# A change to a kernel

A Trainium2 kernel in Tile. Each change is traced through the code before it is run; then its result is given, and at the end why.

## The kernel

This version passes the check below. Parts that the changes do not touch are left out, as marked.

~~~python
from contextlib import ExitStack, nullcontext
import concourse.bass as bass
import concourse.tile as tile
from concourse import mybir
from concourse._compat import with_exitstack
from concourse.masks import make_identity
F32 = mybir.dt.float32
I32 = mybir.dt.int32
AF = mybir.ActivationFunctionType
ALU = mybir.AluOpType
AX = mybir.AxisListType
PSUM = bass.MemoryType.PSUM
P = 128
EPS = 1e-5
NOWHERE = 1 << 20
@with_exitstack
def kernel_body(
    ctx: ExitStack,
    tc: tile.TileContext,
    x: bass.AP,
    context: bass.AP,
    g_xattn: bass.AP,
# ... lines 23 to 32 left out
):
    nc = tc.nc
    B, L, D = x.shape
    M = context.shape[1]
    H, _, DK = w_qs.shape
    E, _, F = w1.shape
    assert (D, M, DK, H % 2, F % P) == (256, 64, 64, 0, 0)
    T = 4
    G = T * P
    NG = B * L // G
    GB = L // G
    NP = H // 2
    NC = D // P
    NF = F // P
    N = B * L
    S = 2 * P
    NS = (2 * N + E * (S - 1)) // S
    SPARE = NS - 2 * N // S
    HG = NG // 2
    NA = -(-(2 * HG * G - E * (S - 1)) // S)
    NB = NS - NA
    SIXES, FIVES = 6, 5
    NW = SIXES + FIVES
    OFTEN, RARELY = 20, 22
    HALF = P // 2
    SPAN = N + 6 * HALF
    BEHIND = 12 * S
    Q = 32
    RW = D + 8
    const = ctx.enter_context(tc.tile_pool(name="const", bufs=1))
    blocks = ctx.enter_context(tc.tile_pool(name="blocks", bufs=1))
    shares = {"group": 8, "weight": 7, "hidden": 2}
    soft = ctx.enter_context(tc.tile_pool(name="soft", bufs=2))
    npool = ctx.enter_context(tc.tile_pool(name="n", bufs=3))
    rows = ctx.enter_context(tc.tile_pool(name="rows", bufs=2))
    work = ctx.enter_context(tc.tile_pool(name="work", bufs=3))
    routed = ctx.enter_context(tc.tile_pool(name="routed", bufs=6))
    small = ctx.enter_context(tc.tile_pool(name="small", bufs=3))
    ps2 = ctx.enter_context(tc.tile_pool(name="ps2", bufs=2, space=PSUM))
    ps1 = ctx.enter_context(tc.tile_pool(name="ps1", bufs=4, space=PSUM))
    def block(shape, name, share):
        return blocks.tile(shape, F32, tag=share, bufs=shares[share], name=name)
    def bank(name, spare=False):
        if spare:
            return ps2.tile([P, 2, 512], F32, tag="ps2", name=name)[:, 0]
        return ps1.tile([P, 512], F32, tag="ps1", name=name)
    xf = x.rearrange("b l d -> (b l) d").rearrange("(g t p) d -> g p t d", p=P, t=T)
    of = out.rearrange("b l d -> (b l) d").rearrange("(g t p) d -> g p t d", p=P, t=T)
    ctx_sb = soft.tile([P, NC, D], F32, tag="pr", name="ctx_sb")
# ... lines 82 to 84 left out
    dram = ctx.enter_context(tc.tile_pool(name="dram", bufs=1, space=bass.MemoryType.DRAM))
    table_rows = E * SPAN + BEHIND
    table = dram.tile([table_rows, RW], F32, tag="table", name="table")
    outf = out.rearrange("b l d -> (b l) d")
    kept = [const.tile([P, T * RW], F32, tag=f"x{g}", name=f"x{g}") for g in range(NG)]
# ... lines 90 to 93 left out
    def later(load):
        for first in first_loads:
            tc.add_manual_dep(
                load.ins,
                first.ins.name,
                mybir.DependencyInfo(mybir.DependencyClass.Sync, mybir.DependencyReason.DATA),
                reason="in turn",
            )
        return load
    def load_heads(w, name, queues, share, heads_of):
        t = block([P, NC, H, DK], name, share)
        def load(heads):
            return [
                later(
                    queue.dma_start(
                        t[:, c, heads], w[heads, c * P : (c + 1) * P, :].rearrange("h p k -> p h k")
                    )
                )
                for c, queue in enumerate(queues)
            ]
# ... lines 114 to 118 left out
    wk, _ = next(load_wk)
# ... lines 120 to 128 left out
    ((wv, _),) = load_heads(w_vs, "wv", (nc.sync, nc.sync), "hidden", [slice(0, H)])
    bias = const.tile([P, D], F32, tag="bias", name="bias")
    nc.sync.dma_start(bias, b_proj.partition_broadcast(P))
    tg = const.tile([P, 2], F32, tag="tg", name="tg")
    nc.sync.dma_start(tg[:, 0:1], g_xattn.partition_broadcast(P))
    nc.sync.dma_start(tg[:, 1:2], g_ffn.partition_broadcast(P))
    W = P // T
    gw = const.tile([P, NC, W], F32, tag="gw", name="gw")
# ... lines 137 to 145 left out
    ident = const.tile([P, P], F32, tag="ident", name="ident")
# ... lines 147 to 149 left out
    eps = const.tile([P, 1], F32, tag="eps", name="eps")
    nc.vector.memset(eps, EPS)
    power = const.tile([P, 1], F32, tag="power", name="power")
    nc.vector.memset(power, -0.5)
    before = const.tile([P, E, E], F32, tag="before", name="before")
# ... lines 155 to 157 left out
    earlier = const.tile([P, P], F32, tag="earlier", name="earlier")
# ... lines 159 to 162 left out
    ones = const.tile([P, P], F32, tag="ones", name="ones")
    nc.gpsimd.memset(ones, 1.0)
    start_row = const.tile([P, E], F32, tag="start_row", name="start_row")
    nc.gpsimd.iota(start_row, pattern=[[SPAN, E]], base=0, channel_multiplier=0, allow_small_or_imprecise_dtypes=True)
    token = const.tile([P, N // P], I32, tag="token", name="token")
    nc.gpsimd.iota(token, pattern=[[P, N // P]], base=0, channel_multiplier=1)
    edge = const.tile([1, N // HALF + 1], F32, tag="edge", name="edge")
    nc.gpsimd.iota(edge, pattern=[[HALF, N // HALF + 1]], base=0, channel_multiplier=0, allow_small_or_imprecise_dtypes=True)
    slot_no = const.tile([1, NB], F32, tag="slot_no", name="slot_no")
    nc.gpsimd.iota(slot_no, pattern=[[1, NB]], base=0, channel_multiplier=0, allow_small_or_imprecise_dtypes=True)
    next_expert = const.tile([1, 3 * E], F32, tag="next_expert", name="next_expert")
# ... lines 174 to 176 left out
    second_half = const.tile([P, 1], I32, tag="second_half", name="second_half")
    nc.gpsimd.memset(second_half, 0)
    nc.gpsimd.memset(second_half[HALF:], 1)
    taken = const.tile([P, E], F32, tag="taken", name="taken")
# ... lines 181 to 186 left out
    empty = const.tile([P, RW], F32, tag="empty", name="empty")
# ... lines 188 to 191 left out
    def apart(tensor, dma, part=None, behind=()):
        writers = [writer for name in behind for writer in written[name]]
        tc.declare_no_dep(dma.ins, group=tensor, keep=writers, reason="different rows")
        tc.add_to_no_dep_group(tensor, dma.ins)
        for writer in writers:
            tc.add_manual_dep(
# ... lines 198 to 204 left out
    def clear(i, n):
        r = table_rows // P // n
        apart(
            "table",
            nc.sync.dma_start(
                table.rearrange("(i p r) w -> i p r w", p=P, r=r)[i],
                empty.unsqueeze(1).to_broadcast([P, r, RW]),
            ),
            "cleared",
        )
    def pinned(instruction, pin=True):
        if pin:
            tc.keep_in_program_order(instruction)
    def ln_stats(groups, name):
        n = len(groups) * T
        mv = small.tile([P, n, 2], F32, tag="mv", name=f"mv_{name}")
        for i in range(n):
            st = small.tile([P, 6], F32, tag="st", name=f"st_{name}_{i}")
# ... lines 223 to 225 left out
        rstd = small.tile([P, n, 1], F32, tag="rstd", name=f"rstd_{name}")
# ... lines 227 to 233 left out
    def ln_norm(g, stats, name):
        mv, rstd = stats[g]
        nT[g] = npool.tile([P, NC, G], F32, tag="nT", name=f"nT_{name}_{g}")
        first = g == 0 and name == "a"
# ... lines 238 to 240 left out
        elif first:
            keep = npool.tile([P, T, D], F32, tag="nT", name=f"keep_{name}_{g}")
        pt = [bank(f"pt_{name}_{g}_{c}", first) for c in range(NC)]
        for t in range(T):
            xn = keep[:, t, :] if keep is not None else work.tile([P, D], F32, tag="xn", name=f"xn_{name}_{g}_{t}")
# ... lines 246 to 258 left out
    def add_bias(g):
        nc.gpsimd.tensor_tensor(
            xg[g], xg[g], bias.unsqueeze(1).to_broadcast([P, T, D]), ALU.add
        )
    def transposed_context():
# ... lines 264 to 272 left out
        ctxT = npool.tile([P, NC, B * M], F32, tag="nT", name="ctxT")
# ... lines 274 to 290 left out
    def place_keys(p0, pk):
        pkv = pk.rearrange("p i (b m) -> p b i m", m=M)
        for j in range(2):
            rows = slice(j * DK, (j + 1) * DK)
            for h, to in enumerate(keys_of):
                to = to[rows, :, p0 : p0 + 2, j * M : (j + 1) * M]
                of = pkv[rows, h * B // 2 : (h + 1) * B // 2]
                copy = nc.vector.tensor_copy if j else nc.scalar.copy
                pinned(copy(to, of))
    def values(ctxT):
        n = 512 // P
        for b0 in range(0, B, 2):
            for p0 in range(0, NP, n):
# ... lines 304 to 321 left out
                yield
    def halves(name, share="group"):
        return [block([P, NP // 2, G], f"{name}_{i}", share) for i in range(2)]
    def of_pair(t, p):
        return t[p // (NP // 2)][:, p % (NP // 2), :]
# ... lines 327 to 340 left out
    def probabilities(g, t, qT):
        sc = ps2.tile([P, NP // 2, 2, 2, M], F32, tag="ps2", name=f"sc_{g}_{t}")
# ... lines 343 to 351 left out
        mx = small.tile([P, H], F32, tag="mx", name=f"mx_{g}_{t}")
        nc.vector.tensor_reduce(mx, scv, AX.X, ALU.max)
        pr = soft.tile([P, H, M], F32, tag="pr", name=f"pr_{g}_{t}")
        nc.vector.tensor_tensor(
            pr, scv, mx.unsqueeze(2).to_broadcast([P, H, M]), ALU.subtract
        )
        nc.scalar.activation(pr, pr, AF.Exp)
        sm = small.tile([P, H], F32, tag="sm", name=f"sm_{g}_{t}")
        nc.vector.tensor_reduce(sm, pr, AX.X, ALU.add)
        inverse = nc.vector.reciprocal(sm, sm)
        newest[:] = [
            nc.gpsimd.tensor_tensor(pr, pr, sm.unsqueeze(2).to_broadcast([P, H, M]), ALU.mult).ins,
            inverse.ins,
        ]
        return pr
    def transpose_probabilities(g, t, pr, aT):
        prv = pr.rearrange("p (i j) m -> p i (j m)", j=2)
        n = 512 // P
        for p0 in range(0, NP, n):
            pt = bank(f"pa_{g}_{t}_{p0}")
            for i in range(n):
                nc.tensor.transpose(pt[:, i * P : (i + 1) * P], prv[:, p0 + i, :], ident)
            nc.scalar.copy(
                aT[p0 // n][:, :, t * P : (t + 1) * P], pt.rearrange("p (i q) -> p i q", i=n)
            )
    def attend(g, pairs, qT, aT):
        for q in range(pairs[0] // 2, pairs[-1] // 2 + 1):
            po = [bank(f"po_{g}_{2 * q + j}") for j in range(2)]
            for r in range(2):
                for j in range(2):
                    half = slice(j * M, (j + 1) * M)
                    i = q * 2 + r
                    nc.tensor.matmul(
                        po[j][r * DK : (r + 1) * DK],
                        vs[half, g // GB, i, :],
                        of_pair(aT, i)[half],
                        start=True,
                        stop=True,
                    )
            for j in range(2):
                own = of_pair(qT, 2 * q + j)
                nc.vector.tensor_tensor(own, po[j], own, ALU.mult)
    def project(g, qT, t0):
        pp = bank(f"pp_{g}_{t0}").rearrange("p (t d) -> p t d", d=D)
        for i in range(2):
            t = t0 + i
            for p in range(NP):
                nc.tensor.matmul(
                    pp[:, i, :],
                    of_pair(qT, p)[:, t * P : (t + 1) * P],
# ... lines 402 to 408 left out
    R = GB * T
    def scores_of(shape, name):
        return small.tile([P] + shape, F32, tag=name.split("_")[0], bufs=1, name=name)
    def logits(g, lg):
        pl = bank(f"pl_{g}")[:, :P]
        for c in range(NC):
            for t in range(T):
                nc.tensor.matmul(
                    pl[t * W : (t + 1) * W],
                    gw[:, c, :],
                    nT[g][:, c, t * P : (t + 1) * P],
                    start=(c == 0),
                    stop=(c == NC - 1),
                )
        lT = work.tile([P, D], F32, tag="xn", name=f"lT_{g}")[:, :P]
        nc.vector.tensor_copy(lT, pl)
        pt = bank(f"pl_t_{g}")[:, :P]
        nc.tensor.transpose(pt, lT, ident)
        first = g % GB * T
        nc.vector.tensor_copy(
            lg[:, first : first + T], pt.rearrange("p (t w) -> p t w", w=W)[:, :, :E]
        )
    def route(lg, name):
        cmp = soft.tile([P, 2, R, E, E], F32, tag="pr", name=f"cmp_{name}")
        ahead, same = cmp[:, 0], cmp[:, 1]
        shape = [P, R, E, E]
        other = lg.unsqueeze(2).to_broadcast(shape)
        own = lg.unsqueeze(3).to_broadcast(shape)
        nc.vector.tensor_tensor(ahead, other, own, ALU.is_gt)
        nc.vector.tensor_tensor(same, other, own, ALU.is_equal)
        nc.vector.tensor_tensor(same, same, before.unsqueeze(1).to_broadcast(shape), ALU.mult)
        nc.vector.tensor_tensor(ahead, ahead, same, ALU.add)
        rank = scores_of([R, E], f"rank_{name}")
# ... lines 442 to 449 left out
        nc.vector.tensor_reduce(top, lg, AX.X, ALU.max)
        nc.vector.tensor_tensor(lg, lg, top.unsqueeze(2).to_broadcast([P, R, E]), ALU.subtract)
        nc.scalar.activation(lg, lg, AF.Exp)
        nc.vector.tensor_tensor(lg, lg, chosen, ALU.mult)
# ... lines 454 to 456 left out
        nc.vector.tensor_scalar(tot, tot, tg[:, 1:2], None, ALU.mult)
        weight = scores_of([R, E], f"weight_{name}")
        nc.vector.tensor_tensor(
            weight, lg, tot.unsqueeze(2).to_broadcast([P, R, E]), ALU.mult
        )
        return rank, weight, chosen, prior
    def place(groups, routing, name):
        rank, weight, chosen, prior = routing
        pr = bank(f"prow_{name}")[:, : R * E]
        nc.tensor.matmul(pr, earlier, chosen.rearrange("p t e -> p (t e)"), start=True, stop=False)
        nc.tensor.matmul(pr, ones, prior.rearrange("p t e -> p (t e)"), start=False, stop=True)
        row = scores_of([R, E], f"row_{name}")
        nc.vector.tensor_tensor(
            row,
            pr.rearrange("p (t e) -> p t e", e=E),
            start_row.unsqueeze(1).to_broadcast([P, R, E]),
            ALU.add,
        )
        of_choice = soft.tile([P, 2, 2, R, E], F32, tag="pr", name=f"of_choice_{name}")
        for k in range(2):
            nc.vector.scalar_tensor_tensor(of_choice[:, k, 0], rank, float(k), row, ALU.is_equal, ALU.mult)
            nc.vector.scalar_tensor_tensor(of_choice[:, k, 1], rank, float(k), weight, ALU.is_equal, ALU.mult)
        found = small.tile([P, 2, 2, R], F32, tag="found", bufs=1, name=f"found_{name}")
        nc.vector.tensor_reduce(found, of_choice, AX.X, ALU.add)
        to_row = routed.tile([P, 2, R], I32, tag="to_row", bufs=B, name=f"to_row_{name}")
# ... lines 482 to 486 left out
    def weigh(groups, places):
        _, found = places
        for i, g in enumerate(groups):
            for k in range(2):
                w = (D + 3, 0)[k]
                nc.vector.tensor_copy(
                    wider_rows[g][:, :, w : w + 1], found[:, k, 1, i * T : (i + 1) * T].unsqueeze(2)
                )
    def enter(groups, places, k, tiles):
        to_row, _ = places
# ... lines 497 to 509 left out
    def counts(name):
        pn = bank(f"pn_{name}")[:, :E]
        nc.tensor.matmul(pn, ones, taken, start=True, stop=True)
        count = const.tile([1, E], F32, tag=f"count_{name}", name=f"count_{name}")
        nc.vector.tensor_copy(count, pn[0:1, :])
        return count
    def edges_past(count, step, n, op, name, lowest=0):
        e = count.shape[1]
        full = soft.tile([1, e, n], F32, tag="pr", name=f"full_{name}")
        nc.vector.tensor_tensor(
            full,
            count.unsqueeze(2).to_broadcast([1, e, n]),
            edge[:, lowest : lowest + (n - 1) * step + 1 : step].unsqueeze(1).to_broadcast([1, e, n]),
            op,
        )
        past = const.tile([1, e], F32, tag=f"past_{name}", name=f"past_{name}")
        nc.vector.tensor_reduce(past, full, AX.X, ALU.add)
        return past
    def sum_before(slots, name):
        terms = soft.tile([1, E, E], F32, tag="pr", name=f"terms_{name}")
        nc.vector.tensor_tensor(
            terms, before[0:1], slots.unsqueeze(1).to_broadcast([1, E, E]), ALU.mult
        )
        total = const.tile([1, E], F32, tag=f"total_{name}", name=f"total_{name}")
        nc.vector.tensor_reduce(total, terms, AX.X, ALU.add)
        return total
    def vector(shape, name):
        return const.tile([1] + shape, F32, tag=name, name=name)
    def units_past(of, end, name):
        n, e = of.shape[1], end.shape[1]
        past = soft.tile([1, n, e], F32, tag="pr", name=f"behind_{name}")
        nc.vector.tensor_tensor(
            past,
            of.unsqueeze(2).to_broadcast([1, n, e]),
            end.unsqueeze(1).to_broadcast([1, n, e]),
            ALU.is_ge,
        )
        return past
    def sum_of_past(past, steps, out, name):
        n, e = past.shape[1:]
        terms = soft.tile([1, n, e], F32, tag="pr", name=f"steps_{name}")
        nc.vector.tensor_tensor(terms, past, steps.unsqueeze(1).to_broadcast([1, n, e]), ALU.mult)
        nc.vector.tensor_reduce(out, terms, AX.X, ALU.add)
    def early_table():
        count = counts("a")
        nc.vector.tensor_scalar(count, count, -float(S), None, ALU.add)
        slots = edges_past(count, 4, N // S, ALU.is_ge, "a")
        left = sum_before(slots, "a")
        nc.vector.tensor_scalar(left, left, -1.0, float(NA), ALU.mult, ALU.add)
        nc.vector.tensor_scalar(left, left, 0.0, None, ALU.max)
        nc.vector.tensor_tensor(slots, slots, left, ALU.min)
        end = sum_before(slots, "end_a")
        nc.vector.tensor_tensor(end, end, slots, ALU.add)
        skip = vector([E], "skip_a")
        nc.vector.tensor_scalar(skip, slots, -float(S), float(SPAN), ALU.mult, ALU.add)
        past = units_past(slot_no[:, :NA], end, "a")
        where = vector([2, NA], "where_a")
        nc.vector.tensor_reduce(where[:, 0], past, AX.X, ALU.add)
        nc.vector.tensor_scalar(where[:, 0], where[:, 0], float(E - 1), None, ALU.min)
        sum_of_past(past, skip, where[:, 1], "skip_a")
        nc.vector.scalar_tensor_tensor(
            where[:, 1], slot_no[:, :NA], float(S), where[:, 1], ALU.mult, ALU.add
        )
        table = const.tile([1, 2, NA], I32, tag="table_a", name="table_a")
        nc.vector.tensor_copy(table, where)
        return table, slots
    def late_table(done):
        count = counts("b")
        v = nc.vector
        def total(of, name):
            out = vector([1], name)
            v.tensor_reduce(out, of, AX.X, ALU.add)
            return out
        def granted(wanted, limit, name):
            given = sum_before(wanted, name)
            v.tensor_scalar(given, given, -1.0, limit, ALU.mult, ALU.add)
            v.scalar_tensor_tensor(given, given, 0.0, wanted, ALU.max, ALU.min)
            return given
        extra = edges_past(count, 1, N // HALF, ALU.is_gt, "halves")
        scaled = vector([E], "scaled")
        v.tensor_scalar(scaled, extra, float(HALF), None, ALU.mult)
        fours = edges_past(scaled, 4, N // S, ALU.is_ge, "fours", 4)
        v.scalar_tensor_tensor(extra, fours, -4.0, extra, ALU.mult, ALU.add)
        v.tensor_tensor(fours, fours, done, ALU.subtract)
        wanted = vector([E], "wanted")
        v.scalar_tensor_tensor(wanted, fours, -2.0, extra, ALU.mult, ALU.add)
# ... lines 596 to 598 left out
        beyond = total(fours, "beyond")
        v.tensor_scalar(beyond, beyond, -float(OFTEN), None, ALU.add)
        spare = total(extra, "spare")
        room = vector([1], "room")
        v.tensor_scalar(room, spare, -float(HALF), float(HALF * (2 * SIXES + FIVES)), ALU.mult, ALU.add)
        room = edges_past(room, 4, E, ALU.is_ge, "room4", 4)
        v.tensor_tensor(room, room, beyond, ALU.min)
        v.scalar_tensor_tensor(wanted, fours, 2.0, extra, ALU.mult, ALU.subtract)
        v.tensor_scalar(wanted, wanted, 5.5, None, ALU.is_gt)
        fewer = granted(wanted, room, "fewer")
        v.tensor_scalar(spare, spare, -float(2 * SIXES + FIVES), None, ALU.add)
        v.scalar_tensor_tensor(spare, beyond, -1.0, spare, ALU.mult, ALU.min)
        v.tensor_tensor(fours, fours, fewer, ALU.subtract)
        v.scalar_tensor_tensor(extra, fewer, 4.0, extra, ALU.mult, ALU.add)
        v.tensor_scalar(wanted, extra, 3.0, None, ALU.is_equal)
        more = granted(wanted, spare, "more")
        v.tensor_tensor(fours, fours, more, ALU.add)
        v.scalar_tensor_tensor(extra, more, -3.0, extra, ALU.mult, ALU.add)
        v.tensor_scalar(scaled, extra, float(HALF), None, ALU.mult)
        sixes = edges_past(scaled, 2, 4, ALU.is_ge, "sixes", 2)
        fives = vector([E], "fives")
        v.scalar_tensor_tensor(fives, sixes, -2.0, extra, ALU.mult, ALU.add)
        over = total(sixes, "over")
        v.tensor_scalar(over, over, -float(SIXES), None, ALU.add)
        left = total(fives, "left")
        v.tensor_scalar(left, left, -float(FIVES), None, ALU.add)
        v.scalar_tensor_tensor(left, over, -1.0, left, ALU.mult, ALU.min)
        raised = granted(fives, left, "raised")
        v.tensor_tensor(wanted, fours, sixes, ALU.subtract)
        v.tensor_tensor(wanted, wanted, fives, ALU.subtract)
        v.tensor_tensor(wanted, wanted, sixes, ALU.min)
        split = granted(wanted, over, "split")
        v.tensor_tensor(raised, raised, split, ALU.subtract)
        v.tensor_tensor(sixes, sixes, raised, ALU.add)
        v.tensor_tensor(fives, fives, raised, ALU.subtract)
        v.tensor_tensor(fives, fives, split, ALU.add)
        units = vector([3, E], "units")
# ... lines 636 to 638 left out
        v.scalar_tensor_tensor(wanted, units[:, 0], 2.0, units[:, 1], ALU.mult, ALU.add)
        v.tensor_tensor(extra, extra, wanted, ALU.subtract)
        v.scalar_tensor_tensor(fours, extra, 0.0, fours, ALU.is_gt, ALU.add)
        v.scalar_tensor_tensor(fours, extra, 4.0, fours, ALU.is_gt, ALU.add)
        v.tensor_tensor(fours, fours, units[:, 0], ALU.subtract)
        v.tensor_tensor(units[:, 2], fours, units[:, 1], ALU.subtract)
        sizes = (S + 2 * HALF, S + HALF, S)
        start = vector([3 * E + 1], "start")
# ... lines 647 to 653 left out
        skip = vector([3 * E], "skip")
        v.tensor_tensor(skip, start[:, 1:], start[:, : 3 * E], ALU.subtract)
        for k in range(3):
            of = skip[:, k * E : (k + 1) * E]
            v.scalar_tensor_tensor(of, units[:, k], -float(sizes[k]), of, ALU.mult, ALU.add)
        end = vector([3, E], "end")
        for k in range(3):
# ... lines 661 to 664 left out
        in_use = const.tile([1, 1], I32, tag="in_use", name="in_use")
        v.tensor_copy(in_use, end[:, 2, E - 1 :])
        gap = vector([3], "gap")
        v.tensor_tensor(gap[:, 0:1], n_wide, n_six, ALU.subtract)
        v.tensor_scalar(gap[:, 1:2], n_six, -float(SIXES), None, ALU.add)
        v.tensor_scalar(gap[:, 2:3], gap[:, 0:1], float(SIXES), None, ALU.add)
# ... lines 671 to 689 left out
        table = const.tile([1, 3, NB], I32, tag="table_b", name="table_b")
        nc.vector.tensor_copy(table, where)
        return table, in_use
    flat = [t[:, : T * D].rearrange("p (t d) -> p t d", d=D) for t in kept]
    inputs = [flat[g][:, i : i + 2] for i in (0, 2) for g in range(HG - 1)], flat[HG:] + flat[2:HG]
    def places(s):
        late, at = (0, s) if s < NA else (1, s - NA)
        return inputs[late][at % len(inputs[late])][:, : 3 if is_wide(s) else 2]
    issued = []
    def tokens_of(s):
        return HG * G if s < NA else N
    def is_wide(s):
        return NA <= s < NA + NW
    def is_half(s):
        return NA + SIXES <= s < NA + NW
    def number(s, row, top):
        of, i = (tables[0], s) if s < NA else (tables[1], s - NA)
        _, values = nc.values_load_multi_w_load_instructions(
            of[0:1, row, i : i + 1],
            engines=[mybir.EngineType.SP],
            min_val=0,
            max_val=top,
            bass_reorder=False,
        )
        return values[0]
    def behind_loads():
        return tc.issue_after(issued[-1]) if issued else nullcontext()
    def load_tokens(s):
        blocks = 3 if is_wide(s) else 2
        ids = routed.tile([P, 3, 2, 2], F32, tag="ids", name=f"ids_{s}")[:, :blocks]
        xin = places(s)
        parts = [(1, 0, 2), (2, 2, 3)][: blocks - 1]
        behind = ["cleared", "table0"] if s < NA else ["cleared", "table0", "table1"]
        assert entered >= (HG if s < NA else NG) * T * 2
        inq = xin.rearrange("p t (i w) -> p (t i) w", w=D // 4)
        for row, first, last in parts:
            n = HALF if row == 2 and is_half(s) else (last - first) * P
            with behind_loads():
                r = number(s, row, table_rows - n)
            of = table[bass.ds(r, n), :]
            for k, w in enumerate((0, D + 2)):
                for p in range(0, P, min(n, P)):
                    rows_of = slice(p, p + min(n, P))
                    with tc.issue_after(load.ins) if k or p else nullcontext():
                        load = nc.sync.dma_start(
                            ids[rows_of, first:last, k],
                            of[:, w : w + 2].rearrange("(t p) c -> p t c", p=min(n, P)),
                        )
                    apart("table", load, behind=behind)
            for c in range(P // Q):
                with tc.issue_after(load.ins):
                    load = nc.sync.dma_start(
                        inq[c * Q : (c + 1) * Q, first * 4 : first * 4 + n // Q],
                        of[:, 2 + c * (D // 4) : 2 + (c + 1) * (D // 4)].rearrange("(i j) w -> j i w", j=Q),
                    )
                apart("table", load, behind=behind)
            issued[:] = [load.ins]
        return ids, xin
    def load_weights(s):
        with behind_loads():
            e = number(s, 0, E - 1)
        w = s - NA
        share = "weight" if s < NA or w % 2 == 0 else "group"
        a = block([P, NC, F], f"w1_{s}", share)
        nc.sync.dma_start(a, w1[bass.ds(e, 1)].rearrange("o (p c) f -> p (o c) f", p=P))
        b = block([P, NF, D], f"w2_{s}", share)
        issued[:] = [
            nc.sync.dma_start(b, w2[bass.ds(e, 1)].rearrange("o (c p) d -> p (o c) d", p=P)).ins
        ]
        return a, b
    def behind_softmax():
        return tc.issue_after(newest[0]) if newest else nullcontext()
    def behind_sums():
        return tc.issue_after(newest[1]) if newest else nullcontext()
    def transposed(s, xin):
        blocks = xin.shape[1]
        n = S + HALF if is_half(s) else blocks * P
        pool, tag = (rows, "xT") if blocks == 2 else (npool, "nT")
        xT = pool.tile([P, NC, n], F32, tag=tag, name=f"xT_{s}")
        nc.vector.transpose(
            xT.rearrange("p c (i j) -> p i c j", j=Q),
            xin.rearrange("p t (i m c) -> p (t i) c m", c=NC, m=Q)[:, : n // Q],
        )
        return xT
    def hidden(s, a, xT):
        n = xT.shape[2]
        if is_wide(s):
            share = "hidden" if (s - NA) % 2 == 0 else "group"
            hT = [block([P, NF // 2, n], f"hT_{s}_{i}", share) for i in range(2)]
        else:
            hT = [block([P, NF, n], f"hT_{s}", "hidden")]
        per_tile = NF // len(hT)
        step = 4 if attention_ends and not is_wide(s) else 2
        for f0 in range(0, NF, step):
            if not attention_ends:
                ph = bank(f"ph_{s}_{f0}").rearrange("p (i n) -> p i n", i=2)
            elif is_wide(s):
                ph = ps2.tile([P, 2, 512], F32, tag="ps2", name=f"ph_{s}_{f0}")[:, :, :n]
            else:
                ph = ps2.tile([P, step, n], F32, tag="ps2", name=f"ph_{s}_{f0}")
            for i in range(step):
                f = f0 + i
                for c in range(NC):
                    nc.tensor.matmul(
                        ph[:, i, :],
                        a[:, c, f * P : (f + 1) * P],
                        xT[:, c, :],
                        start=(c == 0),
                        stop=(c == NC - 1),
                    )
            f1 = f0 % per_tile
            nc.scalar.activation(hT[f0 // per_tile][:, f1 : f1 + step, :], ph, AF.Silu)
            yield hT
    attention_ends = False
    def by_quarters(s):
        return NA <= s < NA + OFTEN - 2
    def quarter_sums(s, b, hT):
        half = [hT[0][:, : NF // 2], hT[0][:, NF // 2 :]] if len(hT) == 1 else hT
        h = [[half[f][:, :, t * P : (t + 1) * P] for f in range(2)] for t in range(2)]
        w = [[b[:, f * NF // 2 : (f + 1) * NF // 2, d * P : (d + 1) * P] for d in range(2)] for f in range(2)]
        sh = block([P, 4, NF // 2, P], f"sh_{s}", "weight")
        sw = block([P, 4, NF // 2, P], f"sw_{s}", "weight")
        for out_, in0, in1, op in (
            (sh[:, 0], h[1][0], h[1][1], ALU.add),
            (sh[:, 1], sh[:, 0], h[0][0], ALU.subtract),
            (sh[:, 2], h[0][0], h[1][0], ALU.subtract),
            (sh[:, 3], h[0][1], sh[:, 1], ALU.subtract),
            (sw[:, 0], w[0][1], w[0][0], ALU.subtract),
            (sw[:, 1], w[1][1], sw[:, 0], ALU.subtract),
            (sw[:, 2], w[1][1], w[0][1], ALU.subtract),
            (sw[:, 3], w[1][0], sw[:, 1], ALU.subtract),
        ):
            nc.vector.tensor_tensor(out_, in0, in1, op)
        return h, w, sh, sw
    def pair_of_blocks(s, ids, y, sums, scatter):
        h, w, sh, sw = sums
        weight = [ids[:, t, 0, 0:1] for t in range(2)]
        scaled = [work.tile([P, D], F32, tag="xn", name=f"q_{s}_{i}") for i in range(2)]
        plain, other = (t.rearrange("p (t d) -> p t d", d=P) for t in scaled)
        out_of = [[y[:, t, d * P : (d + 1) * P] for d in range(2)] for t in range(2)]
        def product(to, left, right, onto=False):
            for f in range(NF // 2):
                nc.tensor.matmul(
                    to,
                    left[:, f, :],
                    right[:, f, :],
                    start=not onto and f == 0,
                    stop=f == NF // 2 - 1,
                    skip_group_check=onto,
                )
        def weighted(to, of, t, plus):
            nc.vector.scalar_tensor_tensor(to, of, weight[t], plus, ALU.mult, ALU.add)
        q = [bank(f"q_{s}_{i}")[:, :P] for i in range(4)]
        product(q[0], h[0][0], w[0][0])
        for t in range(2):
            nc.scalar.activation(plain[:, t], q[0], AF.Copy, scale=weight[t])
        product(q[1], sh[:, 1], sw[:, 1])
        for t in range(2):
            weighted(plain[:, t], q[1], t, plain[:, t])
        product(q[2], sh[:, 2], sw[:, 2])
        weighted(other[:, 1], q[2], 1, plain[:, 1])
        product(q[3], sh[:, 0], sw[:, 0])
        weighted(out_of[1][1], q[3], 1, other[:, 1])
        yield
        product(q[0], h[0][1], w[1][0], True)
        nc.scalar.activation(out_of[0][0], q[0], AF.Copy, scale=weight[0])
        product(q[2], h[1][1], sw[:, 3], True)
        weighted(out_of[1][0], q[2], 1, plain[:, 1])
        scatter(1)
        product(q[3], sh[:, 3], w[1][1], True)
        weighted(out_of[0][1], q[3], 0, plain[:, 0])
        scatter(0)
        yield
    def combine(s, ids, b, y, hT, sums):
        blocks = ids.shape[1]
        n = tokens_of(s)
        of_rows = ids.bitcast(I32)
# ... lines 867 to 871 left out
            if is_half(s):
                half_row = of_rows[:, 2, 0, 1:2]
                nc.vector.tensor_tensor(half_row, half_row, half_row, ALU.add)
                nc.vector.tensor_tensor(half_row, half_row, second_half, ALU.add)
        behind = [f"slot{s - 1}"] if s else ["out0"]
        if s == NA:
            behind.append("out1")
        gathered = None
        if s == NA + OFTEN - 1:
            gathered = flat[0]
            for t in range(blocks):
                gather = nc.gpsimd.indirect_dma_start(
                    out=gathered[:, t],
                    out_offset=None,
                    in_=outf[:n],
                    in_offset=bass.IndirectOffsetOnAxis(ap=of_rows[:, t, 0, 1:2], axis=0),
                    bounds_check=n - 1,
                    oob_is_err=False,
                )
                apart("out", gather, behind=behind)
        def width(t):
            return D // 2 if t == 2 and is_half(s) else D
        def scatter(t):
            w = width(t)
            rows_of = n * D // w
            with behind_softmax():
                rows_added = nc.gpsimd.indirect_dma_start(
                    out=outf.rearrange("n (h d) -> (n h) d", d=w)[:rows_of],
                    out_offset=bass.IndirectOffsetOnAxis(ap=of_rows[:, t, 0, 1:2], axis=0),
                    in_=y[:, t, :w],
                    in_offset=None,
                    bounds_check=rows_of - 1,
                    oob_is_err=False,
                    compute_op=ALU.bypass if gathered is not None else ALU.add,
                )
            apart("out", rows_added, f"slot{s}", behind=behind)
        def add(t):
            weight = ids[:, t, 0, 0:1]
            if gathered is None:
                nc.vector.tensor_scalar(y[:, t, : width(t)], py[t], weight, None, ALU.mult)
            else:
                nc.vector.scalar_tensor_tensor(y[:, t], py[t], weight, gathered[:, t], ALU.mult, ALU.add)
            scatter(t)
        each = attention_ends
        per_tile = NF // len(hT)
        alone = range(blocks)
        if sums:
            yield from pair_of_blocks(s, ids, y, sums, scatter)
            alone = range(2, blocks)
        if attention_ends:
            py = {t: bank(f"py_{s}_{t}")[:, : width(t)] for t in alone}
        else:
            both = bank(f"py_{s}").rearrange("p (t d) -> p t d", d=D)
            py = [both[:, t, :] for t in range(blocks)]
        for t in alone:
            w = width(t)
            m = P * w // D
            for f in range(NF):
                for i in range(D // w):
                    nc.tensor.matmul(
                        py[t][i * m : (i + 1) * m],
                        hT[f // per_tile][:, f % per_tile, t * P : t * P + m],
                        b[:, f, i * w : (i + 1) * w],
                        start=(f == 0),
                        stop=(f == NF - 1),
                    )
            if each:
                add(t)
            yield
        if not each:
            for t in range(blocks):
                add(t)
    tables = []
    def run_slots(slots):
        ahead = 3
        issued.clear()
        tokens, weights = {}, {}
        def load(s):
            if s in slots:
                weights[s] = load_weights(s)
        def load_next(s):
            if s in slots:
                tokens[s] = load_tokens(s)
        for s in slots[:ahead]:
            load(s)
            load_next(s)
        load_next(slots[0] + ahead)
        yield
        yield
        xT = transposed(slots[0], tokens[slots[0]][1])
        yield
        pending = None
        for s in slots:
            a, b = weights.pop(s)
            ids, xin = tokens.pop(s)
            if s == slots[-1] and pending:
                yield from combine(*pending)
                pending = None
            for hT in hidden(s, a, xT):
                yield
            if s + 1 in slots:
                xT = transposed(s + 1, tokens[s + 1][1])
                yield
            if pending:
                yield from combine(*pending)
            pending = (s, ids, b, xin, hT, quarter_sums(s, b, hT) if by_quarters(s) else None)
            load(s + ahead)
            load_next(s + ahead + 1)
        yield from combine(*pending)
    idle = bank("idle")
    for i in range(12):
        pinned(nc.tensor.transpose(idle[:, i % T * P : (i % T + 1) * P], ident, ident))
    ctxT = transposed_context()
    pk = {p0: keys(ctxT, p0) for p0 in (0, 2)}
    stats = ln_stats([0], "a0")
    ln_norm(0, stats, "a")
    for p0 in (0, 2):
        place_keys(p0, pk[p0])
    for p0 in (4, 6):
        place_keys(p0, keys(ctxT, p0))
    stats = ln_stats(list(range(1, GB)), "a1")
    pending_values = values(ctxT)
    held = {}
    def finish(g, step):
        qT, aT = held[g]
        if step >= 2:
            project(g, qT, (step - 2) * 2)
    def leave(g):
        apart("out", nc.scalar.dma_start(of[g], xg[g]), f"out{g // HG}")
    second = {}
    entered = 0
    done = in_use = None
    def after(g, step):
        nonlocal entered
        groups = list(range(g - GB + 1, g + 1))
        if step == 0:
            second.update(ln_stats(groups, f"b{g}"))
        elif step == 1:
            second["logits"] = scores_of([R, E], f"lg_{g}")
            ln_norm(groups[0], second, "b")
            logits(groups[0], second["logits"])
        elif step == 2:
# ... lines 1014 to 1018 left out
        if step >= 4:
            if step == 4:
                weigh(groups, second["places"])
            first, last = min(6 * (step - 4), 2 * R), min(6 * (step - 3), 2 * R)
            with behind_softmax():
                for i in range(first, last):
                    enter(groups, second["places"], i // R, [i % R])
            entered += last - first
    def placing(g):
        nonlocal done, in_use
        second["places"] = place(list(range(g - GB + 1, g + 1)), second["routing"], f"{g}")
        if g == HG - 1:
            of_slots, done = early_table()
            tables.append(of_slots)
        elif g == NG - 1:
            of_slots, in_use = late_table(done)
            tables.append(of_slots)
    slots = run_slots(range(NA + OFTEN))
    pieces = {HG + 2: (0, 0, 1, 1), HG + 3: (3, 3, 2, 2), HG + 4: (3, 3, 3, 3)}
    last = None
# ... lines 1039 to 1049 left out
    for g in range(NG + 1):
        attention_ends = g == NG
        if g < NG:
            qT, aT = qTs[g], halves(f"aT_{g}", "hidden" if g % 2 and g + 1 < NG else "group")
            held[g] = (qT, aT)
        for h in parts[g]:
            if h == len(qTs):
                qTs.append(halves(f"qT_{h}"))
        for t in range(T):
            if t == 0 and g >= 2:
                leave(g - 2)
            if g < NG:
                pr = probabilities(g, t, qT)
            if last:
                transpose_probabilities(*last)
# ... lines 1065 to 1069 left out
            for q in range(NP // 2):
                if g and t == 1:
                    attend(g - 1, range(2 * q, 2 * q + 2), *held[g - 1])
                for h, p in asked[q : q + 1] if q + 1 < NP // 2 else asked[q:]:
                    queries(h, qTs[h], [p])
            if 0 <= g - 1 < NG:
                finish(g - 1, t)
            last = (g, t, pr, aT) if g < NG else None
            if g == 0:
                for _ in range(value_parts[t]):
                    next(pending_values)
            if behind >= 0:
                after(ends, behind)
            if g == 0 and t == 1:
                tc.keep_in_program_order(nc.scalar.activation(tg, tg, AF.Tanh))
                tc.keep_in_program_order(
# ... lines 1086 to 1089 left out
            if g + 2 < NG:
                if t == 0 and (g + 2) % GB == 0:
                    stats = ln_stats(list(range(g + 2, g + 2 + GB)), f"a{g + 2}")
                elif t == 2:
# ... lines 1094 to 1104 left out
        for _ in range((1, 1, 1, 2, 1, 1, 1, 1)[step]):
            next(slots)
    for _ in slots:
        pass
    newest.clear()
    _, used = nc.values_load_multi_w_load_instructions(
        in_use[0:1, 0:1], min_val=0, max_val=NB, bass_reorder=False
    )
    with tc.If(used[0] > OFTEN):
        for _ in run_slots(range(NA + OFTEN, NA + RARELY)):
            pass
        with tc.If(used[0] > RARELY):
            for _ in run_slots(range(NA + RARELY, NS)):
                pass
_INS = [
# ... lines 1120 to 1122 left out
_TRANSPOSED = {"L0_xattn_w_proj", "L0_ffn_gate_w"}
_OUTS = [((4, 1024, 256), "float32")]
def kernel(**inputs):
# ... lines 1126 to 1129 left out
    from concourse.bass_utils import run_bass_kernel_spmd as _run
    nc = _bacc.Bacc("TRN2", target_bir_lowering=False, num_devices=1)
    arrays, args = {}, []
    for name in _INS:
# ... lines 1134 to 1136 left out
        args.append(nc.dram_tensor(f"in_{name}_dram", a.shape, _mybir.dt.from_np(a.dtype), kind="ExternalInput").ap())
    for i, (shape, dtype) in enumerate(_OUTS):
        dt = _mybir.dt.from_np(_np.dtype(dtype))
        args.append(nc.dram_tensor(f"out_{i}_dram", shape, dt, kind="ExternalOutput").ap())
# ... lines 1141 to 1145 left out
~~~

## The check

Each version is built for the chip and then run in the instruction-level simulator with its race detector on. The run must end, and the outputs must be finite and agree with the reference within bounds. A version can fail by a data race, a semaphore race, a deadlock, NaN or inf, wrong values, a read of memory that it has not written, or a refusal by the build. The simulator fills memory that was never written with NaN and refuses most reads of bytes that still belong to an earlier tile. Tile gives a tile its slot at its first write; tiles of one tag take their slots in the order in which the code first writes them, while other ready work may be reordered; a deadlock over slots is found when the kernel is built.

## Change 1, to the kernel above

~~~diff
--- before.py
+++ after.py
@@ -766,10 +766,11 @@
         n = S + HALF if is_half(s) else blocks * P
         pool, tag = (rows, "xT") if blocks == 2 else (npool, "nT")
         xT = pool.tile([P, NC, n], F32, tag=tag, name=f"xT_{s}")
-        nc.vector.transpose(
+        turn = nc.vector.transpose(
             xT.rearrange("p c (i j) -> p i c j", j=Q),
             xin.rearrange("p t (i m c) -> p (t i) c m", c=NC, m=Q)[:, : n // Q],
         )
+        pinned(turn, in_order)
         return xT
     def hidden(s, a, xT):
         n = xT.shape[2]
@@ -800,9 +801,74 @@
             f1 = f0 % per_tile
             nc.scalar.activation(hT[f0 // per_tile][:, f1 : f1 + step, :], ph, AF.Silu)
             yield hT
-    attention_ends = False
+    attention_ends = in_order = False
+    def first_sums(s, a, xT):
+        half = NF // 2 * P
+        sa = block([P, 4, half], f"sa_{s}", "weight")
+        w = [[a[:, c, f * half : (f + 1) * half] for c in range(NC)] for f in range(2)]
+        h = xT.shape[2] // 2
+        sx = kept[(s + 1) % 2][:, : 4 * h].rearrange("p (q n) -> p q n", n=h)
+        x = [[xT[:, c, t * h : (t + 1) * h] for t in range(2)] for c in range(NC)]
+        for out_, in0, in1, op in (
+            (sa[:, 0], w[1][0], w[1][1], ALU.add),
+            (sa[:, 1], sa[:, 0], w[0][0], ALU.subtract),
+            (sx[:, 0], x[0][1], x[0][0], ALU.subtract),
+            (sx[:, 1], x[1][1], sx[:, 0], ALU.subtract),
+            (sa[:, 2], w[0][0], w[1][0], ALU.subtract),
+            (sx[:, 2], x[1][1], x[0][1], ALU.subtract),
+            (sa[:, 3], w[0][1], sa[:, 1], ALU.subtract),
+            (sx[:, 3], x[1][0], sx[:, 1], ALU.subtract),
+        ):
+            pinned(nc.vector.tensor_tensor(out_, in0, in1, op), in_order)
+        return w, x, sa, sx
+    def hidden_by_quarters(s, n, sums):
+        w, x, sa, sx = sums
+        h = n // 2
+        share = "hidden" if (s - NA) % 2 == 0 else "group"
+        hT = [block([P, NF // 2, n], f"hT_{s}_{i}", share) for i in range(2)]
+        per = 2
+        for f0 in range(0, NF // 2, per):
+            banks = [ps2.tile([P, 2, 512], F32, tag="ps2", name=f"ph_{s}_{f0}_{i}") for i in range(2)]
+            q = [banks[i // 2][:, i % 2, : per * h].rearrange("p (f n) -> p f n", n=h) for i in range(4)]
+            u = soft.tile([P, 2, per * h], F32, tag="pr", name=f"u_{s}_{f0}")
+            u2, u3 = (u[:, i].rearrange("p (f n) -> p f n", n=h) for i in range(2))
+            to = [[hT[f][:, f0 : f0 + per, t * h : (t + 1) * h] for t in range(2)] for f in range(2)]
+            def product(to, left, right, onto=False):
+                for f in range(per):
+                    pinned(
+                        nc.tensor.matmul(
+                            to[:, f, :],
+                            left[:, (f0 + f) * P : (f0 + f + 1) * P],
+                            right,
+                            start=not onto and f == 0,
+                            stop=True,
+                            skip_group_check=onto or f > 0,
+                        )
+                    )
+            def plus(to, of, other):
+                pinned(nc.vector.tensor_tensor(to, of, other, ALU.add))
+            def leave_hidden(f, t, of=None):
+                pinned(nc.scalar.activation(to[f][t], to[f][t] if of is None else of, AF.Silu))
+            product(q[0], w[0][0], x[0][0])
+            pinned(nc.scalar.copy(u2, q[0]))
+            product(q[1], sa[:, 1], sx[:, 1])
+            plus(u2, q[1], u2)
+            product(q[2], sa[:, 2], sx[:, 2])
+            plus(u3, q[2], u2)
+            product(q[3], sa[:, 0], sx[:, 0])
+            plus(to[1][1], q[3], u3)
+            leave_hidden(1, 1)
+            product(q[0], w[0][1], x[1][0], True)
+            leave_hidden(0, 0, q[0])
+            product(q[2], w[1][1], sx[:, 3], True)
+            plus(to[1][0], q[2], u2)
+            leave_hidden(1, 0)
+            product(q[3], sa[:, 3], x[1][1], True)
+            plus(to[0][1], q[3], u2)
+            leave_hidden(0, 1)
+            yield hT
     def by_quarters(s):
-        return NA <= s < NA + OFTEN - 2
+        return NA + NW <= s < NA + OFTEN - 2
     def quarter_sums(s, b, hT):
         half = [hT[0][:, : NF // 2], hT[0][:, NF // 2 :]] if len(hT) == 1 else hT
         h = [[half[f][:, :, t * P : (t + 1) * P] for f in range(2)] for t in range(2)]
@@ -908,7 +974,8 @@
         def add(t):
             weight = ids[:, t, 0, 0:1]
             if gathered is None:
-                nc.vector.tensor_scalar(y[:, t, : width(t)], py[t], weight, None, ALU.mult)
+                scaled = nc.vector.tensor_scalar(y[:, t, : width(t)], py[t], weight, None, ALU.mult)
+                pinned(scaled, in_order)
             else:
                 nc.vector.scalar_tensor_tensor(y[:, t], py[t], weight, gathered[:, t], ALU.mult, ALU.add)
             scatter(t)
@@ -928,13 +995,14 @@
             m = P * w // D
             for f in range(NF):
                 for i in range(D // w):
-                    nc.tensor.matmul(
+                    product = nc.tensor.matmul(
                         py[t][i * m : (i + 1) * m],
                         hT[f // per_tile][:, f % per_tile, t * P : t * P + m],
                         b[:, f, i * w : (i + 1) * w],
                         start=(f == 0),
                         stop=(f == NF - 1),
                     )
+                    pinned(product, in_order)
             if each:
                 add(t)
             yield
@@ -943,6 +1011,7 @@
                 add(t)
     tables = []
     def run_slots(slots):
+        nonlocal in_order
         ahead = 3
         issued.clear()
         tokens, weights = {}, {}
@@ -960,17 +1029,21 @@
         yield
         xT = transposed(slots[0], tokens[slots[0]][1])
         yield
-        pending = None
+        pending = first = None
         for s in slots:
+            in_order = is_wide(s)
             a, b = weights.pop(s)
             ids, xin = tokens.pop(s)
             if s == slots[-1] and pending:
                 yield from combine(*pending)
                 pending = None
-            for hT in hidden(s, a, xT):
+            for hT in hidden_by_quarters(s, xT.shape[2], first) if first else hidden(s, a, xT):
                 yield
+            first = None
             if s + 1 in slots:
                 xT = transposed(s + 1, tokens[s + 1][1])
+                if is_wide(s + 1):
+                    first = first_sums(s + 1, weights[s + 1][0], xT)
                 yield
             if pending:
                 yield from combine(*pending)
~~~

### Trace

1. The diff, hunk by hunk.
 - `transposed`: the VectorE transpose into `xT` is pinned when `in_order`.
 - `attention_ends = in_order = False`; new `first_sums` (tag "weight" tile `sa`, `sx` in `kept[(s + 1) % 2]`) and `hidden_by_quarters` (tags "hidden"/"group" for `hT`, "ps2" for four banks, "pr" for `u`); `by_quarters` now starts at `NA + NW`.
 - `add`: the scaling of `py[t]` is pinned when `in_order`.
 - `combine`: its matmuls are pinned when `in_order`.
 - `run_slots`: `nonlocal in_order`, set by `is_wide(s)`; `first` selects the new path for wide slots.

2. Sizes. G=512, B·L=4096, so NG=8, HG=4, GB=2. Key groups p0 = 0, 2, 4, 6 give NP=8, so a "group" tile from `halves` is 4·512 = 2048 floats. E and F are not printed. With E=8, NA = ceil((4096−2040)/256) = 9; for other E the number NA shifts. The wide slots are NA..NA+10. If NF=8, `w1` is 2·1024 = 2048 floats and `sa` is 4·512 = 2048 floats, the same size. `hidden` already splits a wide `hT` in two, which fits NF=8 (8·384 = 3072 > 2048) and would be pointless at NF=4.

3. Is the arithmetic right? With A=w, B=x: `sa` holds A21+A22, that minus A11, A11−A21, and A12 minus the second. `sx` holds B12−B11, B22 minus that, B22−B12, and B21 minus the second. `u2` = A11·B11 + sa1·sx1; `u3` adds sa2·sx2; C22 = u3 + sa0·sx0. C11 = q0 + A12·B21, C21 = u2 + q2 + A22·sx3, C12 = u2 + q3 + sa3·B22. These are the Winograd identities with the sign of the last sum absorbed. Correct.

4. Do the written bits serve `start=not onto and f == 0`? Each `q[i]` has its own bank: 2·192 = 384 floats for n=384, 320 for n=320, both under 512. The f=0 matmul clears the bank's bits; f=1 finds its columns clear and overwrites; the `onto` products find set bits and add. The Trainium skill's PSUM page states that rule, and VectorE/ScalarE reads do not alter the bits. PE order is held by `pinned`. Closed.

5. Operands: every `plus` has one PSUM input and one SBUF input; the PSUM page allows VectorE one tensor input from PSUM. `sx` and `sa` sums are SBUF only. Matmul operands are SBUF, 128 columns stationary and at most 192 moving. Legal.

6. Does `sx` overwrite live data? It needs 4·192 = 768 of 1056 floats. Slot 9 uses `kept[0]`, slot 10 `kept[1]`. Early slots cycle six places: s=6 in flat[0], s=7 in flat[1], s=8 in flat[2]. `combine(6)` is written in trip 7 and `combine(7)` in trip 8, before `first_sums(9)` and `first_sums(10)` overwrite (for `kept[1]`, trip 9). Late inputs use flat 4–7, 2, 3. Slot 28's `gathered = flat[0]` comes after slot 19. All eight parts are written before being read. Closed.

7. Does "weight" run short of its 7? Before `sa_9`: b_7, b_8, a_9 and b_9 can be live, which makes five with `sa_9`. A middle trip, s=12: b_11 lies in "group"; b_12 pends, a_13 and b_13 are in "group"? Parity w=4 puts 13 (w=4) in "weight" and 12 (w=3) in "group". Correction: at s=12 the live weight tiles are b_11 (w=2), a_13, b_13 and the new `sa_13`: four. At s=20, `sh` and `sw` add two to a similar count. Closed.

8. "hidden" has `"hidden": 2`. Who holds the two slots when trip 9 begins? Each early slot makes one tile, `hT = [block([P, NF, n], f"hT_{s}", "hidden")]`. hT_7 and hT_8 hold both. hT_7 is freed by `combine(7)` in trip 8. hT_8 is read only by `combine(8)`, which is written in trip 9 after the loop over `hidden_by_quarters`.

9. Trip 9, w=0: `share = "hidden" if (s - NA) % 2 == 0`, so hT_9_0 and hT_9_1 both want "hidden". The first write is `plus(to[1][1], q[3], u3)`, into hT_9_1, which takes hT_7's slot. The next new tile is written by `leave_hidden(0, 0, q[0])`, into hT_9_0: it needs the slot of hT_8. Can `combine(8)` be moved ahead to free it?

10. In the earlier version it could: wide `hidden` wrote hT_9_1 only at f0=4, and neither its matmuls nor those of `combine(8)` were pinned, so ready `combine(8)` matmuls could be scheduled in between. Now trip 9 begins with `in_order = is_wide(s)` = True, and `combine(*pending)` runs inside that trip, so `pinned(product, in_order)` pins the matmuls of slot 8. `sums` is None for slot 8, so all its matmuls go through this line. The matmuls of `hidden_by_quarters` are pinned too, and come first in program order.

11. Can PE at least reach `combine(8)` without hT_9_0? For f0=0 the products need only a, xT, sa, sx and the two "ps2" tiles; they can all issue. At f0=2, `product(q[0], ...)` writes a new "ps2" tile. The pool has `bufs=2` and both were taken by f0=0. The first holds q[0] and q[1], and its q[0] is released only after `leave_hidden(0, 0, q[0])`; the second holds q[3], read by `plus(to[0][1], q[3], u2)`, which also writes hT_9_0.

12. The ring: both readers wait for hT_9_0's slot; that slot waits for the matmuls of `combine(8)`; they are pinned behind the f0=2 products on PE; those wait for "ps2" tiles held by the two readers. With NF=8 the loop `range(0, NF // 2, 2)` has trips 0 and 2, so the ring closes. Only NF=4 would have no second trip, and step 2 speaks against that.

13. Later trips: slot 10 uses "group"; slot 11 takes "hidden" after `combine(9)` in trip 10. They show no such ring. `u` in "pr" is 768 floats with two buffers and frees in order. No other fault was found.

14. Forecast: the numbers, bits and reuse of `kept` hold. The fault met is at the first wide slot: pinned hidden products need a slot that only later pinned matmuls release. It depends on no timing, so the build should find a deadlock over slots. The remaining doubt is F, which is not printed, and the exact strength of `keep_in_program_order`.

Verdict before the run: it deadlocks (chance of passing: 14 in 100).

### Result

The version deadlocked.

~~~text
DeadlockException: Deadlock detected!
Tile hT_9_0_4267 (needed by I-4287, InstActivation from kernel.py::851) is waiting for a slot of tag 'hidden' of pool 'blocks' (bufs=2); all of that tag's slots are held by hT_8_4160, hT_9_1_4268.
Tile ph_9_2_0_4296 (needed by I-4299, InstMatmult from kernel.py::839) is waiting for a slot of tag 'ps2' of pool 'ps2' (bufs=2); all of that tag's slots are held by ph_9_0_0_4269, ph_9_0_1_4270.
If the tiles on a line above must be live at the same time, raise bufs= for their tag or give some of them another tag.
  line 1214, in kernel: with _tile.TileContext(nc) as tc:
~~~

## Trying a fix

Steps 8 to 12 found it: hT_8_4160 is the slot that hT_9_0_4267 awaits, and ph_9_2_0_4296 is the "ps2" write that blocks the pinned matmuls of `combine(8)`. The repair must put those matmuls before slot NA's hidden products, keeping both pinned.

~~~diff
--- before.py
+++ after.py
@@ -1035,5 +1035,5 @@
             a, b = weights.pop(s)
             ids, xin = tokens.pop(s)
-            if s == slots[-1] and pending:
+            if s in (NA, slots[-1]) and pending:
                 yield from combine(*pending)
                 pending = None
~~~

The matmuls of slot 8 now precede the f0=2 products, so hT_8 leaves before hT_9_0 must enter. Trip 9 yields as often as before, and later wide slots alternate tags. Slot 20 meets two held "hidden" slots too, but its products and those of `combine(19)` are unpinned. If attention has not ended, `combine(8)` takes its shared-bank form. A hidden fault in left-out lines or in the new arithmetic remains the main risk. Chance of passing: 77 in 100.

The patched version passed the check.

The run passed, so the reordering of slots 8 and 9 breaks the ring; the patched version was not run on a chip. It cures the fault for the check and keeps both pins, but gives up running slot 9's hidden products ahead of `combine(8)`. "The repair must put those matmuls before" is too strong: `pinned(product, is_wide(s))` in `combine` would leave slot 8's matmuls unpinned, which no run tested.

## Why change 1 failed

Rule, from the code and message: pinned work must not wait, directly or through work on other engines, for a slot that only later pinned work on its own engine releases.

Before the change the same `share` line stood in `hidden`, but no matmul there or in `combine` was pinned, so `combine(8)` could run in between. The message names both waits; the pinned link comes from the code.

On a chip. The build stops while the instructions are being ordered, so no program exists and nothing reaches a chip.

The trace in hindsight. Steps 8 to 12 decided it, and the ring they draw holds. Step 11's "need only" leaves something out: the second product into `q[3]` also waits for `plus(to[1][1], q[3], u3)`, which writes hT_9_1. That tile has its slot, so the f0=0 products can still all issue. Step 7's "b_11 lies in "group"" is false: w=2 puts it in "weight", as the same step then corrects. Its counts also leave out a_8 and sa_12, which the hidden products written just before still read; with them the counts are six and five, within the 7. The doubt about F is settled: the tile named for f0=2 shows a second trip, so `NF // 2` exceeds 2. The number 9 for `NA`, a guess from E=8 in step 2, agrees with the tile names. That pinning really holds `combine(8)` back is read from the code, since the message prints no such edge; the pass of the patched version, which changes only where `combine(8)` is written, bears it out.

To carry over. When a change pins work of two stages on one engine, check that no pinned instruction written earlier waits, directly or through another engine, for a slot that only pinned work written later on that engine frees. Where a new path begins, count the tiles the previous slot still holds.
